# A change to a kernel

A Trainium2 kernel in raw Bass. Each change is traced through the code before it is run; then its result is given, and at the end why.

## The inputs

From the reference program:

~~~python
kernel_name = 'mk_rec_standalone_d1_rec_r8_1b6151'
~~~

The reference program's inputs, by name, type and shape:

~~~text
r_user_dense: float32 [1024, 25]
r_user_id: int32 [1024]
r_item_id: int32 [1024]
r_item_category: int32 [1024]
r_item_dur_bkt: int32 [1024]
r_item_dense: float32 [1024, 3]
r_history_seq: int32 [1024, 200]
L0_rec_user_W: float32 [25000, 64]
L0_rec_item_W: float32 [62500, 64]
L0_rec_cat_W: float32 [1000, 16]
L0_rec_dur_W: float32 [20, 8]
L0_rec_hist_W: float32 [62501, 64]
L0_rec_aW0: float32 [256, 64]
L0_rec_ab0: float32 [64]
L0_rec_aW1: float32 [64, 32]
L0_rec_ab1: float32 [32]
L0_rec_aW2: float32 [32, 1]
L0_rec_ab2: float32 [1]
L0_rec_mW0: float32 [244, 256]
L0_rec_mb0: float32 [256]
L0_rec_mW1: float32 [256, 128]
L0_rec_mb1: float32 [128]
L0_rec_mW2: float32 [128, 1]
L0_rec_mb2: float32 [1]
~~~

## The kernel

This version passes the check below. Parts that the changes do not touch are left out, as marked.

~~~python
from contextlib import ExitStack
import concourse.bass as bass
from concourse import mybir
ACT = mybir.ActivationFunctionType
ALU = mybir.AluOpType
AX = mybir.AxisListType
F32 = mybir.dt.float32
I32 = mybir.dt.int32
U32 = mybir.dt.uint32
def build_recommender(
    nc, user_dense, user_id, item_id, item_category, item_dur_bkt, item_dense, history_seq,
    user_W, item_W, cat_W, dur_W, hist_W, aW0, ab0, aW1, ab1, aW2, ab2,
    mW0, mb0, mW1, mb1, mW2, mb2, out,
):
    P = 128
    BATCH, HISTORY = history_seq.shape
    TILES = BATCH // P
    D = hist_W.shape[1]
    LAST = hist_W.shape[0] - 1
    LAST_KEY = float(-LAST)
    A0, A1 = aW0.shape[1], aW1.shape[1]
    UNIT = 8
    SLOTS = 2
    HALF = UNIT // 2
    N = HALF * P
    BLOCK = SLOTS * UNIT
    BLOCKS = -(-HISTORY // BLOCK)
    COLS = BLOCKS * BLOCK
    HEAD = 4
    LEAST = (HEAD - 1) * BLOCK
    REST_GROUP = 3
    REST_GROUPS = -(-(BLOCKS - HEAD) // REST_GROUP)
    REST_START = HEAD * BLOCK
    C_DIM, DUR_DIM = cat_W.shape[1], dur_W.shape[1]
    UD, ID = user_dense.shape[1], item_dense.shape[1]
    X_UD = 2 * D
    X_ID = X_UD + UD
    X_POOL = X_ID + ID
    X_DIM = X_POOL + D
    X_IDS = X_DIM
    M0, M1 = mW0.shape[1], mW1.shape[1]
    X_HI = X_DIM - P
    CD_AT = -(-X_HI // 32) * 32
    CD = C_DIM + DUR_DIM
    X_K = CD_AT + CD
    LAG = 2
    CAT_CHUNKS = -(-cat_W.shape[0] // P)
    CHUNKS = CAT_CHUNKS + 1
    MASKED = -1000000000.0
    def per_row(ap):
        if len(ap.shape) == 1:
            return ap.rearrange("(p t) -> p t", t=TILES)
        return ap.rearrange("(p t) n -> p t n", t=TILES)
    ctx = ExitStack()
    with ctx:
        def sb(name, shape, dt=F32):
            return ctx.enter_context(nc.sbuf_tensor(name, shape, dt))
        def bank(name):
            return ctx.enter_context(nc.psum_tensor(name, [P, N], F32))
        def sem(name):
            return ctx.enter_context(nc.semaphore(name))
        def slot_sems(name):
            return [sem(f"{name}_{s}") for s in range(SLOTS)]
# ... lines 64 to 93 left out
        wa = sb("wa", [D, A0])
        wb = sb("wb", [D, A0])
        wd = sb("wd", [D, A0])
        w0 = sb("w0", [2 * D, A0])
        w_item = sb("w_item", [D, 2 * A0])
        b0 = sb("b0", [2 * A0, 1])
        w1 = sb("w1", [2 * A0, 2 * A1])
        b1 = sb("b1", [2 * A1, 1])
        w2 = sb("w2", [2 * A1, 2])
        b2 = sb("b2", [P, 1])
        mw0_lo = sb("mw0_lo", [P, M0])
        mw0_hi = sb("mw0_hi", [X_K, M0])
# ... lines 106 to 108 left out
        mbias1 = sb("mbias1", [M1, 1])
        mbias2 = sb("mbias2", [P, 1])
        last_row = sb("last_row", [P, D])
        item_term = sb("item_term", [2 * A0, TILES * P])
        feat = sb("feat", [P, 2, SLOTS, UNIT, 2 * D])
        featT = sb("featT", [2 * D, SLOTS, 2 * N])
        h0 = sb("h0", [2 * A0, SLOTS, N])
        h1 = sb("h1", [2 * A1, SLOTS, N])
        SCORE_COLS = 2 * COLS + UNIT
        scores = sb("scores", [P, SCORE_COLS])
# ... lines 119 to 134 left out
        x_rows = sb("x_rows", [P, TILES, D + UD + ID])
# ... lines 136 to 145 left out
        m1 = sb("m1", [M1, P])
        neg_mbias2 = sb("neg_mbias2", [P, 1])
        z_slots = sb("z_slots", [P, TILES + LAG])
        z = z_slots[:, LAG:]
# ... lines 150 to 166 left out
        history_loaded = sem("history_loaded")
        attention_weights_loaded = sem("attention_weights_loaded")
        mlp_loaded = sem("mlp_loaded")
        weights_cleared = sem("weights_cleared")
        identity_step = sem("identity_step")
        mlp_cleared = sem("mlp_cleared")
# ... lines 173 to 181 left out
        pick_step = sem("pick_step")
        features_picked = sem("features_picked")
        items_landed = sem("items_landed")
        users_landed = sem("users_landed")
        fold_step = sem("fold_step")
        cleared = sem("cleared")
# ... lines 188 to 224 left out
        sort_step = sem("sort_step")
        dve_passed = sem("dve_passed")
        block_sorted = sem("block_sorted")
        pool_step = sem("pool_step")
# ... lines 229 to 233 left out
        history_pooled = sem("history_pooled")
        x_taken = sem("x_taken")
        diagonals_ready = sem("diagonals_ready")
        x_transposed = sem("x_transposed")
        xT_copied = sem("xT_copied")
        one_hot_ready = sem("one_hot_ready")
        cd_summed = sem("cd_summed")
        cd_copied = sem("cd_copied")
        last_x_transposed = sem("last_x_transposed")
        last_xT_copied = sem("last_xT_copied")
        m0_summed = sem("m0_summed")
        m0_ready = sem("m0_ready")
        m1_summed = sem("m1_summed")
        m1_ready = sem("m1_ready")
        m2_summed = sem("m2_summed")
        z_ready = sem("z_ready")
        sigmoid_step = sem("sigmoid_step")
        exp_z = sem("exp_z")
        unsort_step = sem("unsort_step")
        out_stored = sem("out_stored")
        block = ctx.enter_context(nc.Block())
        def blocks_of(columns):
            return (columns + (BLOCK - 1)) >> 4
        block_registers = {}
        def block_at(eng, group, n):
            eng.reg_mov(block_registers[eng], eng.snap(group * REST_GROUP + n + HEAD))
            return eng.snap(block_registers[eng], min_val=HEAD, max_val=BLOCKS - 1)
        def item_of(t):
            return x_slots[:, bass.ds(t + LAG, 1), 0:D]
        def columns_of(eng, t):
            return eng.value_load(needed[0:1, bass.ds(t, 1)], min_val=0, max_val=HISTORY)
        def own_columns_of(eng, t):
            return eng.value_load(own_most[0:1, bass.ds(t, 1)], min_val=0, max_val=HISTORY)
        MLP_LOADS = 16 * (12 + M0 // P)
        ATTENTION_LOADS = 16 * 14
        @block.sync
        def _(sp):
            sp.dma_start(ids[:, 1, :], per_row(user_id)).then_inc(user_ids_loaded, 16)
            sp.dma_start(history[:, :, :], per_row(history_seq)).then_inc(history_loaded, 16)
            sp.wait_ge(mlp_cleared, 1)
            full = cat_W.shape[0] // P
            for dst, src in (
                (cd_rows[:, 0:full, 0:C_DIM], cat_W[0:full * P, :].rearrange("(c p) n -> p c n", p=P)),
                (cd_rows[0:cat_W.shape[0] - full * P, full, 0:C_DIM], cat_W[full * P:, :]),
                (cd_rows[0:dur_W.shape[0], CAT_CHUNKS, C_DIM:CD], dur_W),
                (mw0_lo[:, :], mW0[0:P, :]), (mw0_hi[0:X_HI, :], mW0[P + CD:, :]), (mw0_hi[CD_AT:X_K, :], mW0[P:P + CD, :]),
                (mw1[:, :, :], mW1.rearrange("(c p) n -> p c n", p=P)), (mw2[:, :], mW2),
                *((mbias0[:, m:m + 1], mb0[m * P:(m + 1) * P].rearrange("(p a) -> p a", a=1)) for m in range(M0 // P)),
                (mbias1[:, :], mb1.rearrange("(p a) -> p a", a=1)),
                (mbias2[:, :], mb2.rearrange("(p a) -> p a", a=1).broadcast_to([P, 1])),
                (x_rows[:, :, D:D + UD], per_row(user_dense)),
                (x_rows[:, :, D + UD:], per_row(item_dense)),
            ):
                sp.dma_start(dst, src).then_inc(mlp_loaded, 16)
            base = sp.alloc_register("sp_blocks")
            sp.reg_mov(base, 1)
            blocks_now = sp.alloc_register("sp_blocks_now")
            landed_count = [[sp.alloc_register(f"sp_landed_{b}_{s}") for s in range(SLOTS)] for b in range(2)]
            filled_count = [sp.alloc_register(f"sp_filled_{s}") for s in range(SLOTS)]
            for register in (*landed_count[0], *landed_count[1], *filled_count):
                sp.reg_mov(register, 0)
            sp.wait_ge(attention_weights_loaded, ATTENTION_LOADS)
            sp.wait_ge(needed_ready, 1)
            def gathered(b, s, columns):
                sp.reg_add(landed_count[b][s], landed_count[b][s], 16 * columns)
            def pass_on(b, s):
                sp.wait_ge(landed[b][s], landed_count[b][s])
                sp.sem_inc(rows_ready[s], 1)
            def pass_on_block(b):
                for s in range(SLOTS):
                    gathered(b, s, UNIT)
                    pass_on(b, s)
            def fill(g, s, start):
                sp.wait_ge(hist_kept[s], g)
                sp.wait_ge(transposed_hi[s], g)
                sp.sem_inc(sp_passed, 1)
                sp.dma_start(feat[:, (HEAD - 1) & 1, s, start:UNIT, 0:D],
                             last_row[:, :].unsqueeze(1).broadcast_to([P, UNIT - start, D])).then_inc(filled[s], 16)
                sp.reg_add(filled_count[s], filled_count[s], 16)
                sp.wait_ge(filled[s], filled_count[s])
                sp.sem_inc(sp_passed, 1)
            with sp.Fori(0, TILES) as t:
                columns = own_columns_of(sp, t)
# ... lines 317 to 348 left out
        def _(pool):
            nc.gpsimd.memset(w1[:, :], 0.0).then_inc(weights_cleared, 1)
            nc.gpsimd.memset(w2[:, :], 0.0).then_inc(weights_cleared, 1)
            nc.gpsimd.memset(identity[:, :], 0.0).then_inc(identity_step, 1)
            pool.wait_ge(identity_step, 1)
# ... lines 354 to 361 left out
            for t in range(TILES):
                pool.indirect_dma_start(
                    x_rows[:, t, 0:D], None, user_W,
                    bass.IndirectOffsetOnAxis(ap=ids_clamped[:, 1, t:t + 1], axis=0),
                ).then_inc(users_landed, 16)
            nc.gpsimd.memset(keys_sorted[:, :, :], LAST_KEY).then_inc(cleared, 1)
            pool.wait_ge(ids_step, 2)
# ... lines 369 to 373 left out
            def buffers_free(s, count):
                pool.wait_ge(hist_kept[s], count)
                pool.wait_ge(transposed_hi[s], count)
                pool.sem_inc(pool_passed, 1)
            def gather(b, s, columns, index):
                for k in columns:
                    pool.indirect_dma_start(
                        feat[:, b, s, k, 0:D], None, hist_W,
                        bass.IndirectOffsetOnAxis(ap=index[:, s * UNIT + k:s * UNIT + k + 1], axis=0),
                    ).then_inc(landed[b][s], 16)
# ... lines 384 to 400 left out
                        gather(v & 1, s, range(UNIT), index_head[:, v, :])
                pool.reg_mov(after_odd, 1)
                def gather_columns(start):
                    s, k = divmod(start, UNIT)
                    if k == 0:
                        buffers_free(s, before + (HEAD - 1))
                    gather((HEAD - 1) & 1, s, [k], index_head[:, HEAD - 1, :])
                    if start < BLOCK - 1:
                        with pool.If(columns > LEAST + start + 1):
                            gather_columns(start + 1)
                with pool.If(columns > LEAST):
                    pool.reg_mov(blocks_now, HEAD)
                    pool.reg_mov(after_odd, 0)
                    pool.wait_ge(index_ready[HEAD - 1], t + 1)
                    gather_columns(0)
                    with pool.If(columns > REST_START):
                        with pool.Fori(HEAD, BLOCKS) as v:
                            with pool.If(columns > v * BLOCK):
                                pool.reg_add(rest_count, rest_count, 1)
                                pool.wait_ge(rest_index_ready, rest_count)
                                for s in range(SLOTS):
                                    buffers_free(s, before + v + 1)
                                    gather(0, s, range(UNIT), index_rest)
                        pool.reg_mov(blocks_now, pool.snap(blocks_of(columns)))
                        pool.reg_mov(after_odd, 1)
                pool.reg_add(base, base, blocks_now)
            pool.wait_ge(weights_ready, 1)
            two = slice(BLOCK, 3 * BLOCK)
            nc.gpsimd.tensor_tensor(weighted_two, hist[:, (TILES - 1) & 1, two, :],
                                    own_exp[:, two].unsqueeze(2).broadcast_to([P, 2 * BLOCK, D]), ALU.mult).then_inc(weighted_ready, 1)
        @block.scalar
        def _(act):
            for n, table_ids in ((0, item_id), (2, item_category), (3, item_dur_bkt)):
                act.dma_start(ids[:, n, :], per_row(table_ids)).then_inc(ids_loaded, 16)
            for counted in (*hist_kept, *copied_lo, *copied_hi, *relu0_done, *relu1_done, *scored,
                            x_taken, xT_copied, m0_ready, m1_ready, z_ready):
                act.sem_inc(counted, 1)
            for counted in hist_kept:
                act.sem_inc(counted, 1)
            loads = [
                (wa[:, :], aW0[0:D, :]), (wb[:, :], aW0[D:2 * D, :]), (w0[D:2 * D, :], aW0[2 * D:3 * D, :]),
                (wd[:, :], aW0[3 * D:4 * D, :]),
                (b2[:, :], ab2.rearrange("(p a) -> p a", a=1).broadcast_to([P, 1])),
                (last_row[:, :], hist_W[LAST:LAST + 1, :].broadcast_to([P, D])),
            ]
            for h in range(2):
                loads += [(b0[h * A0:(h + 1) * A0, :], ab0.rearrange("(p a) -> p a", a=1)),
                          (b1[h * A1:(h + 1) * A1, :], ab1.rearrange("(p a) -> p a", a=1))]
            for h in range(2):
                loads += [(w1[h * A0:(h + 1) * A0, h * A1:(h + 1) * A1], aW1),
                          (w2[h * A1:(h + 1) * A1, h:h + 1], aW2)]
            assert 16 * len(loads) == ATTENTION_LOADS
            for n, (dst, src) in enumerate(loads):
                if n == len(loads) - 4:
                    act.wait_ge(weights_cleared, 2)
                act.dma_start(dst, src).then_inc(attention_weights_loaded, 16)
            act.wait_ge(keys_step, 5)
            for t in range(TILES):
                last = nc.scalar.activation(signs[:, t, :], wrapped[:, t, :], ACT.Sign, scale=-1.0, bias=sign_bias[:, :],
                                            accum_out=sign_sums[:, t:t + 1])
            last.then_inc(signs_summed, 1)
            act.wait_ge(attention_weights_loaded, ATTENTION_LOADS)
            act.wait_ge(mlp_loaded, MLP_LOADS)
            nc.scalar.activation(neg_mbias2[:, :], mbias2[:, :], ACT.Copy, scale=-1.0).then_inc(sigmoid_step, 1)
            act.wait_ge(items_transposed, 2)
            nc.scalar.activation(itemT[:, N:2 * N], p_hi[0:D, :], ACT.Copy).then_inc(itemT_copied, 1)
            for c in range(2):
                act.wait_ge(item_term_summed, c + 1)
                nc.scalar.activation(item_term[:, c * N:(c + 1) * N], p_h0[c][:, :], ACT.Identity,
                                     bias=b0[:, :]).then_inc(item_term_ready, 1)
            act.wait_ge(last_transposed, 2)
            nc.scalar.activation(featT[:, 1, N:2 * N], p_hi[:, :], ACT.Copy).then_inc(last_copied_hi, 1)
            act.wait_ge(last_added, 2)
            nc.scalar.activation(h0[:, 1, :], h0[:, 1, :], ACT.Relu).then_inc(last_relu0, 1)
            act.wait_ge(last_l1, 1)
            nc.scalar.activation(h1[:, 1, :], p_h1[0:2 * A1, :], ACT.Relu, bias=b1[:, :]).then_inc(last_relu1, 1)
            act.wait_ge(users_landed, 16 * TILES)
            act.wait_ge(items_landed, 16 * TILES)
            act.wait_ge(needed_ready, 1)
            block_registers[act] = act.alloc_register("act_block")
            base = act.alloc_register("act_blocks")
            act.reg_mov(base, 1)
            late_at = act.alloc_register("act_late_scores")
            act.reg_mov(late_at, 2 * COLS)
            def relu1(s, g):
                act.wait_ge(layer2_done[s], g)
                act.wait_ge(layer1_done[s], g + 1)
                nc.scalar.activation(h1[:, s, :], p_h1[0:2 * A1, :], ACT.Relu, bias=b1[:, :]).then_inc(relu1_done[s], 1)
            def put_scores(s, g, at):
                act.wait_ge(layer2_done[s], g + 1)
                nc.scalar.activation(scores[:, bass.ds(at, UNIT)], p_score[:, s * UNIT:(s + 1) * UNIT], ACT.Identity,
                                     bias=b2[:, :]).then_inc(scored[s], 1)
            def exponentials(t):
                act.wait_ge(max_ready, t + 1)
                nc.scalar.activation(expd[:, :], tile_scores[:, :], ACT.Exp,
                                     bias=neg_max[:, :], accum_out=exp_sum[:, :]).then_inc(exp_ready, 1)
            def act_unit(t, v, g, s, b, between=lambda: None):
                act.wait_ge(rows_ready[s], g)
                nc.scalar.activation(
                    hist[:, bass.ds(t & 1, 1), bass.ds(v * BLOCK + s * UNIT, UNIT), :].rearrange("p a c d -> p (a c) d"),
                    feat[:, b, s, :, 0:D], ACT.Copy).then_inc(hist_kept[s], 1)
                act.wait_ge(transposed_lo[s], g + 1)
                nc.scalar.activation(featT[:, s, 0:N], p_lo[:, :], ACT.Copy).then_inc(copied_lo[s], 1)
                act.wait_ge(transposed_hi[s], g + 2)
                nc.scalar.activation(featT[:, s, N:2 * N], p_hi[:, :], ACT.Copy).then_inc(copied_hi[s], 1)
                relu1(1 - s, g)
                between()
                act.wait_ge(item_added[s], g + 1)
                nc.scalar.activation(h0[:, s, :], h0[:, s, :], ACT.Relu).then_inc(relu0_done[s], 1)
                if s == 0:
                    put_scores(1, g, act.snap(late_at, min_val=0, max_val=SCORE_COLS - UNIT))
                else:
                    put_scores(0, g, (t & 1) * COLS + v * BLOCK)
                    act.reg_mov(late_at, act.snap((t & 1) * COLS + v * BLOCK + UNIT))
            def take_x(t):
                if isinstance(t, int) and t == TILES:
                    act.wait_ge(history_pooled, t + 1)
                act.wait_ge(x_transposed, t + 1)
                nc.scalar.activation(x_now[:, D:2 * D].unsqueeze(1), x_slots[:, bass.ds(t, 1), 0:D], ACT.Copy)
                if isinstance(t, int) and t > TILES:
                    nc.scalar.activation(x_now[:, X_DIM:], x_slots[:, t, 2 * D:], ACT.Copy).then_inc(x_taken, 1)
                else:
                    nc.scalar.activation(x_now[:, X_POOL:].unsqueeze(1), x_slots[:, bass.ds(t, 1), D:], ACT.Copy).then_inc(x_taken, 1)
                act.wait_ge(x_taken, t + 2)
                act.sem_inc(act_passed, 1)
                for n in range(2):
                    ins = nc.scalar.activation(ids_diagonal[:, n, :], identity[:, :], ACT.Copy,
                                               scale=x_now[:, X_IDS + n:X_IDS + n + 1])
                ins.then_inc(diagonals_ready, 1)
            def copy_xT(t):
                act.wait_ge(m0_summed, t + 1)
                act.wait_ge(x_transposed, t + 2)
                if isinstance(t, int) and t > TILES:
                    act.wait_ge(one_hot_ready, t + 2)
                last = nc.scalar.activation(xT_lo[:, :], p_xT[0], ACT.Copy)
                if not (isinstance(t, int) and t > TILES):
                    last = nc.scalar.activation(xT_hi[0:X_HI, :], p_xT[1][0:X_HI, :], ACT.Copy)
                last.then_inc(xT_copied, 1)
            def copy_cd(t):
                act.wait_ge(cd_summed, t + 2)
                nc.scalar.activation(xT_hi[CD_AT:X_K, :], p_cd, ACT.Copy).then_inc(cd_copied, 1)
            def copy_last_xT():
                act.wait_ge(last_x_transposed, 1)
                nc.scalar.activation(xT_hi[0:X_HI, :], p_xT[1][0:X_HI, :], ACT.Copy).then_inc(last_xT_copied, 1)
            def relu_m0(t):
                act.wait_ge(m1_summed, t + 1)
                act.wait_ge(m0_summed, t + 2)
                for m in range(M0 // P):
                    ins = nc.scalar.activation(m0[:, m, :], p_m0[:, m * P:(m + 1) * P], ACT.Relu, bias=mbias0[:, m:m + 1])
                ins.then_inc(m0_ready, 1)
            def relu_m1(t):
                act.wait_ge(m2_summed, t + 1)
                act.wait_ge(m1_summed, t + 2)
                nc.scalar.activation(m1[:, :], p_m1, ACT.Relu, bias=mbias1[:, :]).then_inc(m1_ready, 1)
            def put_z(t):
                act.wait_ge(m2_summed, t + 2)
                nc.scalar.activation(z_slots[:, bass.ds(t, 1)], p_z, ACT.Copy).then_inc(z_ready, 1)
            mlp_steps = {(0, 0): take_x, (0, 1): copy_xT, (1, 0): copy_cd, (1, 1): relu_m0, (2, 0): relu_m1, (2, 1): put_z}
            with act.Fori(0, TILES) as t:
                columns = columns_of(act, t + 1)
                before = act.snap(base, min_val=1, max_val=TILES * BLOCKS + 1)
                act.wait_ge(history_pooled, t + 1)
                act.sem_inc(act_passed, 1)
                act.wait_ge(scores_reset, t + 1)
                act.sem_inc(act_passed, 1)
                for v in range(HEAD - 1):
                    for s in range(SLOTS):
# ... lines 568 to 595 left out
            put_z(TILES + 1)
            act.wait_ge(sigmoid_step, 1)
            act.wait_ge(z_ready, TILES + LAG + 1)
            nc.scalar.activation(z, z, ACT.Exp, scale=-1.0, bias=neg_mbias2[:, :]).then_inc(exp_z, 1)
        @block.tensor
        def _(pe):
            for counted in (*transposed_lo, *transposed_hi, *layer0_done, *layer1_done, *layer2_done,
                            x_transposed, cd_summed, m0_summed, m1_summed, m2_summed):
                pe.sem_inc(counted, 1)
            for counted in transposed_hi:
                pe.sem_inc(counted, 1)
            pe.wait_ge(identity_step, 2)
            pe.wait_ge(order_step, 8)
# ... lines 609 to 612 left out
            pe.wait_ge(items_landed, 16 * TILES)
            for c, dst in enumerate((p_lo, p_hi)):
                for k in range(HALF):
                    last = nc.tensor.transpose(dst[0:D, k * P:(k + 1) * P], x[:, c * HALF + k, 0:D], identity[:, :])
                last.then_inc(items_transposed, 1)
            pe.wait_ge(fold_step, 3)
# ... lines 619 to 622 left out
            pe.wait_ge(last_feat, 2)
            for c, dst in enumerate((p_lo, p_hi)):
                for k in range(HALF):
                    last = nc.tensor.transpose(dst[:, k * P:(k + 1) * P], last_unit[:, c * HALF + k, :], identity[:, :])
                last.then_inc(last_transposed, 1)
            pe.wait_ge(last_copied_lo, 1)
            pe.wait_ge(item_term_ready, 2)
            nc.tensor.matmul(p_h0[1][0:A0, :], w0[:, :], featT[:, 1, 0:N], start=True, stop=True)
            pe.wait_ge(last_copied_hi, 1)
            nc.tensor.matmul(p_h0[1][A0:2 * A0, :], w0[:, :], featT[:, 1, N:2 * N],
                             start=True, stop=True).then_inc(last_l0, 1)
            pe.wait_ge(last_relu0, 1)
            nc.tensor.matmul(p_h1[0:2 * A1, :], w1[:, :], h0[:, 1, :], start=True, stop=True).then_inc(last_l1, 1)
            pe.wait_ge(last_relu1, 1)
            for k in range(HALF):
                last = nc.tensor.matmul(p_score[:, k:UNIT:HALF], h1[:, 1, k * P:(k + 1) * P], w2[:, :],
                                        start=True, stop=True)
            last.then_inc(last_l2, 1)
            pe.wait_ge(last_scored, 1)
            pe.wait_ge(mlp_loaded, MLP_LOADS)
            pe.wait_ge(needed_ready, 1)
            block_registers[pe] = pe.alloc_register("pe_block")
            base = pe.alloc_register("pe_blocks")
            pe.reg_mov(base, 1)
            def layer1(s, g):
                pe.wait_ge(relu1_done[1 - s], g if s == 1 else g + 1)
                pe.wait_ge(relu0_done[s], g if s == 1 else g + 1)
                nc.tensor.matmul(p_h1[0:2 * A1, :], w1[:, :], h0[:, s, :], start=True, stop=True).then_inc(layer1_done[s], 1)
            def layer2(s, g):
                pe.wait_ge(scored[s], g)
                pe.wait_ge(relu1_done[s], g + 1)
                for k in range(HALF):
                    last = nc.tensor.matmul(p_score[:, s * UNIT + k:(s + 1) * UNIT:HALF],
                                            h1[:, s, k * P:(k + 1) * P], w2[:, :], start=True, stop=True)
                last.then_inc(layer2_done[s], 1)
# ... lines 658 to 675 left out
            def transpose_x(t):
                pe.wait_ge(one_hot_ready, t + 1)
                pe.wait_ge(xT_copied, t + 1)
                pe.wait_ge(features_picked, t + 1)
                pe.wait_ge(diagonals_ready, t + 1)
                nc.tensor.transpose(p_xT[0], x_now[:, 0:P], identity[:, :])
                if not (isinstance(t, int) and t > TILES):
                    nc.tensor.transpose(p_xT[1][0:X_HI, :], x_now[:, P:X_DIM], identity[:, :])
                for n in range(2):
                    last = nc.tensor.matmul(p_ids[:, n * P:(n + 1) * P], ones[:, :], ids_diagonal[:, n, :],
                                            start=True, stop=True)
                last.then_inc(x_transposed, 1)
            def sum_cd(t):
                pe.wait_ge(z_ready, t + 1)
                pe.wait_ge(one_hot_ready, t + 2)
                for c in range(CHUNKS):
                    last = nc.tensor.matmul(p_cd, cd_rows[:, c, :], one_hot[:, c, :], start=(c == 0), stop=(c == CHUNKS - 1))
                last.then_inc(cd_summed, 1)
            def transpose_last_x():
                pe.wait_ge(xT_copied, TILES + LAG + 1)
                pe.wait_ge(history_pooled, TILES + LAG)
                nc.tensor.transpose(p_xT[1][0:X_HI, :], x_now[:, P:X_DIM], identity[:, :]).then_inc(last_x_transposed, 1)
                pe.wait_ge(last_xT_copied, 1)
            def sum_m0(t):
                pe.wait_ge(m0_ready, t + 1)
                pe.wait_ge(xT_copied, t + 2)
                pe.wait_ge(cd_copied, t + 1)
                for m in range(M0 // P):
                    nc.tensor.matmul(p_m0[:, m * P:(m + 1) * P], mw0_lo[:, m * P:(m + 1) * P], xT_lo[:, :],
                                     start=True, stop=False)
                    last = nc.tensor.matmul(p_m0[:, m * P:(m + 1) * P], mw0_hi[:, m * P:(m + 1) * P], xT_hi[:, :],
                                            start=False, stop=True)
                last.then_inc(m0_summed, 1)
            def sum_m1(t):
                pe.wait_ge(m1_ready, t + 1)
                pe.wait_ge(m0_ready, t + 2)
                for m in range(M0 // P):
                    last = nc.tensor.matmul(p_m1, mw1[:, m, :], m0[:, m, :], start=(m == 0), stop=(m == M0 // P - 1))
                last.then_inc(m1_summed, 1)
            def sum_m2(t):
                pe.wait_ge(m1_ready, t + 2)
                nc.tensor.matmul(p_z, m1[:, :], mw2[:, :], start=True, stop=True).then_inc(m2_summed, 1)
# ... lines 718 to 750 left out
        def _(dve):
# ... lines 752 to 755 left out
            dve.sem_inc(pool_step, 3)
            nc.vector.memset(sign_bias[:, :], LAST - 0.5).then_inc(cleared, 1)
            for never_written, value in ((ones, 1.0), (masked, MASKED), (own_exp, 0.0), (pooled, 0.0), (scores, 0.0),
                                         (xT_hi, 0.0)):
# ... lines 760 to 804 left out
            nc.vector.tensor_tensor(beats[:, :, :], rank_by[:, :].unsqueeze(1).broadcast_to(by_row),
                                    rank_by[:, :].unsqueeze(2).broadcast_to(by_row), ALU.is_gt).then_inc(order_step, 1)
            dve.wait_ge(order_step, 4)
            nc.vector.tensor_reduce(rank[:, :], beats[:, :, :], op=ALU.add, axis=AX.X).then_inc(order_step, 1)
            dve.wait_ge(order_step, 5)
            dve.wait_ge(cleared, 9)
            nc.vector.tensor_tensor(row_of[:, LAG:LAG + TILES, :], rank[:, :].unsqueeze(1).broadcast_to(by_row),
                                    numbers[:, 1, :].unsqueeze(2).broadcast_to(by_row), ALU.is_equal).then_inc(order_step, 1)
            dve.wait_ge(order_step, 6)
            tile_rows = row_of[:, LAG:LAG + TILES, :]
# ... lines 815 to 827 left out
            def pick_keys(t):
                return nc.vector.tensor_tensor(picked, keys[:, :, :],
                                               row_of[:, bass.ds(t + LAG, 1), :].rearrange("p a r -> p (a r)").unsqueeze(2)
                                               .broadcast_to([P, TILES, HISTORY]), ALU.mult)
            def sum_keys(destination):
                return nc.vector.tensor_reduce(destination, picked.rearrange("p r c -> p c r"), op=ALU.add, axis=AX.X)
            def load_keys():
                return nc.vector.tensor_copy(unsorted[:, :], keys_next[:, :])
            def pick_features(t, picks):
                dve.wait_ge(x_transposed, t + 1)
                dve.wait_ge(pick_step, picks)
                dve.sem_inc(dve_passed, 1)
                products = picked_flat[:, 0:TILES * (D + UD + ID)].rearrange("p (r c) -> p r c", r=TILES)
                nc.vector.tensor_tensor(products, x_rows[:, :, :],
                                        row_of[:, bass.ds(t, 1), :].rearrange("p a r -> p (a r)").unsqueeze(2)
                                        .broadcast_to([P, TILES, D + UD + ID]), ALU.mult).then_inc(pick_step, 1)
                dve.wait_ge(pick_step, picks + 1)
                for destination, source in ((x_now[:, 0:D], products[:, :, 0:D]), (x_now[:, X_UD:X_POOL], products[:, :, D:])):
                    last = nc.vector.tensor_reduce(destination, source.rearrange("p r c -> p c r"), op=ALU.add, axis=AX.X)
                last.then_inc(features_picked, 1)
                dve.wait_ge(features_picked, t + 1)
                dve.sem_inc(pick_step, 1)
            found = top[:, :, :].rearrange("p s c -> p (s c)")
            def sort_block(t, v, sorted_before):
                dve.wait_ge(block_sorted, sorted_before)
                for s in range(SLOTS):
                    dve.wait_ge(sort_step, sorted_before * 4 + 2 * s)
                    dve.sem_inc(dve_passed, 1)
                    nc.vector.max(out=top[:, s, :], in_=unsorted[:, :]).then_inc(sort_step, 1)
                    dve.wait_ge(sort_step, sorted_before * 4 + 2 * s + 1)
                    dve.sem_inc(dve_passed, 1)
                    nc.vector.match_replace(out=unsorted[:, :], in_to_replace=top[:, s, :], in_values=unsorted[:, :],
                                            imm_value=LAST_KEY).then_inc(sort_step, 1)
                nc.vector.tensor_copy(keys_sorted[:, bass.ds(t + 1, 1), bass.ds(v * BLOCK, BLOCK)], found.unsqueeze(1))
            def index_block(destination):
                nc.vector.tensor_scalar(destination, found, -1.0, 0.0, ALU.mult, ALU.max).then_inc(block_sorted, 1)
            def index_head_block(v, sorted_before):
                index_block(index_head[:, v, :])
                dve.wait_ge(block_sorted, sorted_before + 1)
                dve.sem_inc(index_ready[v], 1)
            def index_rest_block(t, v):
                index_block(index_rest_sorted[:, bass.ds(t & 1, 1), bass.ds((v - HEAD) * BLOCK, BLOCK)]
                            .rearrange("p a c -> p (a c)"))
            def pool_block(t, v, pooled_before):
# ... lines 872 to 874 left out
                nc.vector.tensor_tensor(
                    weighted[:, :, :], hist[:, bass.ds(t & 1, 1), columns, :].rearrange("p a c d -> p (a c) d"),
                    own_exp[:, columns].unsqueeze(2).broadcast_to([P, BLOCK, D]), ALU.mult).then_inc(pool_step, 1)
                dve.wait_ge(pool_step, pooled_before * 3 + 1)
                nc.vector.tensor_reduce(part[:, :], weighted[:, :, :].rearrange("p c d -> p d c"), op=ALU.add,
# ... lines 880 to 882 left out
                dve.wait_ge(pool_step, pooled_before * 3 + 3)
                dve.sem_inc(dve_passed, 1)
            pick_keys(0).then_inc(keys_step, 1)
            dve.wait_ge(keys_step, 7)
# ... lines 887 to 900 left out
            dve.wait_ge(counts_step, 4)
            dve.wait_ge(attention_weights_loaded, ATTENTION_LOADS)
            nc.vector.tensor_tensor(w0[0:D, :], wa[:, :], wd[:, :], ALU.add).then_inc(fold_step, 1)
            for h in range(2):
                nc.vector.tensor_tensor(w_item[:, h * A0:(h + 1) * A0], wb[:, :], wd[:, :],
                                        ALU.subtract).then_inc(fold_step, 1)
            dve.wait_ge(items_transposed, 1)
            nc.vector.tensor_copy(itemT[:, 0:N], p_lo[0:D, :]).then_inc(itemT_copied, 1)
            last_rows = last_row[:, :].unsqueeze(1).broadcast_to([P, TILES, D])
            nc.vector.tensor_copy(last_unit[:, :, 0:D], last_rows).then_inc(last_feat, 1)
            dve.wait_ge(items_landed, 16 * TILES)
# ... lines 912 to 919 left out
            for h in range(2):
                part_rows = slice(h * A0, (h + 1) * A0)
                nc.vector.tensor_tensor(h0[part_rows, 1, :], p_h0[1][part_rows, :], item_term[part_rows, h * N:(h + 1) * N],
                                        ALU.add).then_inc(last_added, 1)
# ... lines 924 to 935 left out
            dve.wait_ge(last_l2, 1)
            nc.vector.tensor_scalar(last_score[:, :], p_score[:, 0:TILES], b2[:, :], None, ALU.add).then_inc(last_scored, 1)
            dve.wait_ge(last_scored, 1)
            block_registers[dve] = dve.alloc_register("dve_block")
# ... lines 940 to 945 left out
            TILE_STEPS = 8
            TILE_PICKS = 4
            def softmax(t, steps_before):
# ... lines 949 to 951 left out
                dve.wait_ge(tile_step, steps_before + 3)
                dve.sem_inc(dve_passed, 1)
                nc.vector.copy_predicated(tile_scores[:, :], padding[:, :], masked[:, :]).then_inc(tile_step, 1)
                dve.wait_ge(tile_step, steps_before + 4)
                nc.vector.tensor_reduce(neg_max[:, :], tile_scores[:, :], op=ALU.max, axis=AX.X, negate=True).then_inc(max_ready, 1)
                dve.wait_ge(exp_ready, t + 1)
                nc.vector.reciprocal(inv_sum[:, :], exp_sum[:, :]).then_inc(tile_step, 1)
                nc.vector.scalar_tensor_tensor(out=last_exp[:, :].unsqueeze(1), in0=tile_keys, scalar=LAST_KEY,
                                               in1=expd[:, :].unsqueeze(1), op0=ALU.is_le, op1=ALU.mult,
                                               accum_out=last_exp_sum[:, :]).then_inc(tile_step, 1)
                dve.wait_ge(tile_step, steps_before + 6)
                nc.vector.tensor_tensor(own_exp[:, 0:HISTORY], expd[:, :], last_exp[:, :], ALU.subtract).then_inc(tile_step, 1)
                nc.vector.tensor_scalar(pooled[:, :], last_row[:, :], last_exp_sum[:, :], None, ALU.mult).then_inc(tile_step, 1)
                dve.wait_ge(tile_step, steps_before + 8)
                dve.sem_inc(dve_passed, 1)
            def finish_pooling(t):
                nc.vector.tensor_scalar(x_slots[:, bass.ds(t, 1), D:2 * D], pooled[:, :].unsqueeze(1),
                                        inv_sum[:, :], None, ALU.mult).then_inc(history_pooled, 1)
            def dve_unit(t, g, s, b, between):
                dve.wait_ge(rows_ready[s], g)
                nc.vector.tensor_tensor(feat[:, b, s, :, D:2 * D], feat[:, b, s, :, 0:D],
                                        item_of(t).broadcast_to([P, UNIT, D]), ALU.mult).then_inc(product_ready[s], 1)
                between()
                dve.wait_ge(layer1_done[s], g + s)
                dve.wait_ge(layer0_done[s], g + 1)
                nc.vector.tensor_tensor(
                    h0[:, s, :].rearrange("p (k b) -> p k b", k=HALF), p_h0[s][:, :].rearrange("p (k b) -> p k b", k=HALF),
                    item_term[:, bass.ds(t * P, P)].unsqueeze(1).broadcast_to([P, HALF, P]),
                    ALU.add).then_inc(item_added[s], 1)
            def mark_ids(t):
                dve.wait_ge(cd_summed, t + 1)
                if isinstance(t, int) and t > TILES:
                    dve.wait_ge(x_transposed, t + 2)
                else:
                    dve.wait_ge(xT_copied, t + 2)
                nc.vector.tensor_tensor(one_hot[:, 0:CAT_CHUNKS, :], p_ids[:, 0:P].unsqueeze(1).broadcast_to([P, CAT_CHUNKS, P]),
                                        row_numbers[:, :].unsqueeze(2).broadcast_to([P, CAT_CHUNKS, P]), ALU.is_equal)
                nc.vector.tensor_tensor(one_hot[:, CAT_CHUNKS, :], p_ids[:, P:2 * P], row_numbers[:, 0:1].broadcast_to([P, P]),
                                        ALU.is_equal).then_inc(one_hot_ready, 1)
            columns_at = [dve.alloc_register(f"dve_columns_{name}") for name in ("before", "now", "next", "most")]
            dve.reg_mov(columns_at[0], 0)
            dve.reg_mov(columns_at[1], columns_of(dve, 1))
            dve.reg_mov(columns_at[2], columns_of(dve, 2))
            dve.reg_mov(columns_at[3], dve.value_load(needed_most[0:1, 0:1], min_val=0, max_val=HISTORY))
            with dve.Fori(0, TILES) as t:
                columns_before, columns, columns_next, columns_most = (
                    dve.snap(register, min_val=0, max_val=HISTORY) for register in columns_at)
                before = dve.snap(base, min_val=1, max_val=(TILES - 1) * BLOCKS + 1)
                sorted_before = dve.snap(before + blocks_of(columns))
                pooled_before = dve.snap(pooled_base, min_val=1, max_val=TILES * BLOCKS + 1)
                steps_before = dve.snap(t * TILE_STEPS)
                picks = dve.snap(t * TILE_PICKS + 2)
                dve.wait_ge(sort_step, sorted_before * 4)
                dve.wait_ge(pick_step, picks)
                load_keys().then_inc(tile_step, 1)
                nc.vector.tensor_copy(scores[:, bass.ds((t & 1) * COLS, COLS)],
                                      last_score[:, bass.ds(t, 1)].broadcast_to([P, COLS])).then_inc(scores_reset, 1)
                dve.wait_ge(tile_step, steps_before + 1)
                dve.sem_inc(dve_passed, 1)
                for v in range(HEAD - 1):
                    def sort_next():
                        sort_block(t + 1, v, sorted_before + v)
                        if v == 0:
                            pick_features(t, picks)
                        if v == 1:
                            mark_ids(t)
                        if v == 2:
                            dve.wait_ge(pick_step, picks + 2)
                            pick_keys(t + 2).then_inc(pick_step, 1)
                    def pool_last():
                        index_head_block(v, sorted_before + v)
                        if v == 0:
                            dve.wait_ge(scored[1], before + 1)
                            softmax(t, steps_before)
                        with dve.If(columns_before > v * BLOCK):
                            pool_block(t + 1, v, pooled_before + v)
                        if v == 2:
                            dve.wait_ge(pick_step, picks + 3)
                            sum_keys(keys_next[:, :]).then_inc(pick_step, 1)
# ... lines 1031 to 1035 left out
                with dve.If(columns_most > LEAST):
                    v = HEAD - 1
                    with dve.If(columns > LEAST):
                        def sort_next():
                            with dve.If(columns_next > LEAST):
                                sort_block(t + 1, v, sorted_before + v)
                        def pool_last():
                            with dve.If(columns_next > LEAST):
                                index_head_block(v, sorted_before + v)
                            with dve.If(columns_before > LEAST):
                                pool_block(t + 1, v, pooled_before + v)
# ... lines 1047 to 1050 left out
                    with dve.If(columns_most > REST_START):
                        with dve.Fori(0, REST_GROUPS) as group:
                            with dve.If(columns_most > group * (REST_GROUP * BLOCK) + REST_START):
                                with dve.Fori(0, REST_GROUP) as n:
                                    start = dve.snap((group * REST_GROUP + n) * BLOCK + REST_START)
                                    with dve.If(columns > start):
# ... lines 1057 to 1062 left out
                                        dve.wait_ge(rest_index_ready, rest_count)
                                        dve.sem_inc(dve_passed, 1)
                                        def sort_next():
                                            with dve.If(columns_next > start):
                                                sort_block(t + 1, v, sorted_before + v)
                                                index_rest_block(t + 1, v)
                                        def pool_last():
                                            with dve.If(columns_before > start):
                                                pool_block(t + 1, v, pooled_before + v)
                                        dve_unit(t, before + v, 0, 0, sort_next)
                                        dve_unit(t, before + v, 1, 0, pool_last)
                                    with dve.Else():
                                        with dve.If(columns_before > start):
                                            v = block_at(dve, group, n)
                                            pool_block(t + 1, v, pooled_before + v)
                                        dve.sem_inc(dve_passed, 1)
                finish_pooling(t + 1)
                dve.wait_ge(history_pooled, t + 2)
                dve.sem_inc(dve_passed, 1)
                dve.reg_add(base, base, dve.snap(blocks_of(columns)))
                dve.reg_add(pooled_base, pooled_base, dve.snap(blocks_of(columns_before)))
# ... lines 1084 to 1091 left out
            softmax(TILES, TILES * TILE_STEPS - 1)
            dve.sem_inc(weights_ready, 1)
            pool_block(TILES - 1, 0, pooled_before)
            mark_ids(TILES)
# ... lines 1096 to 1100 left out
            dve.wait_ge(pool_step, pooled_before * 3 + 9)
            dve.sem_inc(dve_passed, 1)
            mark_ids(TILES + 1)
            with dve.If(columns > LEAST):
# ... lines 1105 to 1114 left out
            dve.wait_ge(exp_z, 2)
            nc.vector.reciprocal(z, z).then_inc(sigmoid_step, 1)
            dve.wait_ge(sigmoid_step, 2)
            nc.vector.tensor_tensor(beats[:, :, :], z.unsqueeze(1).broadcast_to(by_row),
                                    tile_rows.rearrange("p t r -> p r t"), ALU.mult).then_inc(unsort_step, 1)
            dve.wait_ge(unsort_step, 1)
            nc.vector.tensor_reduce(scores_out[:, :], beats[:, :, :], op=ALU.add, axis=AX.X).then_inc(unsort_step, 1)
_INS = ['r_user_dense', 'r_user_id', 'r_item_id', 'r_item_category', 'r_item_dur_bkt', 'r_item_dense', 'r_history_seq',
# ... lines 1123 to 1125 left out
def kernel(**inputs):
# ... lines 1127 to 1132 left out
    for name in _INS:
        a = np.ascontiguousarray(inputs[name])
        arrays[f"in_{name}"] = a
        args.append(nc.dram_tensor(f"in_{name}", a.shape, _mybir.dt.from_np(a.dtype), kind="ExternalInput").ap())
    batch = inputs['r_history_seq'].shape[0]
    out = nc.dram_tensor("out_0", [batch], _mybir.dt.float32, kind="ExternalOutput").ap()
# ... lines 1139 to 1142 left out
~~~

## The check

Each version is built for the chip and then run in the instruction-level simulator with its race detector on. The run must end, and the outputs must be finite and agree with the reference within bounds. A version can fail by a data race, a semaphore race, a deadlock, NaN or inf, wrong values, a read of memory that it has not written, or a refusal by the build. The simulator fills memory that was never written with NaN and refuses most reads of bytes that still belong to an earlier tile.

## Change 1, to the kernel above

~~~diff
--- before.py
+++ after.py
@@ -270,6 +270,23 @@
         def _(sp):
             sp.dma_start(ids[:, 1, :], per_row(user_id)).then_inc(user_ids_loaded, 16)
             sp.dma_start(history[:, :, :], per_row(history_seq)).then_inc(history_loaded, 16)
+            loads = [
+                (wa[:, :], aW0[0:D, :]), (wb[:, :], aW0[D:2 * D, :]), (w0[D:2 * D, :], aW0[2 * D:3 * D, :]),
+                (wd[:, :], aW0[3 * D:4 * D, :]),
+                (b2[:, :], ab2.rearrange("(p a) -> p a", a=1).broadcast_to([P, 1])),
+                (last_row[:, :], hist_W[LAST:LAST + 1, :].broadcast_to([P, D])),
+            ]
+            for h in range(2):
+                loads += [(b0[h * A0:(h + 1) * A0, :], ab0.rearrange("(p a) -> p a", a=1)),
+                          (b1[h * A1:(h + 1) * A1, :], ab1.rearrange("(p a) -> p a", a=1))]
+            for h in range(2):
+                loads += [(w1[h * A0:(h + 1) * A0, h * A1:(h + 1) * A1], aW1),
+                          (w2[h * A1:(h + 1) * A1, h:h + 1], aW2)]
+            assert 16 * len(loads) == ATTENTION_LOADS
+            for n, (dst, src) in enumerate(loads):
+                if n == len(loads) - 4:
+                    sp.wait_ge(weights_cleared, 2)
+                sp.dma_start(dst, src).then_inc(attention_weights_loaded, 16)
             sp.wait_ge(mlp_cleared, 1)
             full = cat_W.shape[0] // P
             for dst, src in (
@@ -437,31 +454,12 @@
                 act.sem_inc(counted, 1)
             for counted in hist_kept:
                 act.sem_inc(counted, 1)
-            loads = [
-                (wa[:, :], aW0[0:D, :]), (wb[:, :], aW0[D:2 * D, :]), (w0[D:2 * D, :], aW0[2 * D:3 * D, :]),
-                (wd[:, :], aW0[3 * D:4 * D, :]),
-                (b2[:, :], ab2.rearrange("(p a) -> p a", a=1).broadcast_to([P, 1])),
-                (last_row[:, :], hist_W[LAST:LAST + 1, :].broadcast_to([P, D])),
-            ]
-            for h in range(2):
-                loads += [(b0[h * A0:(h + 1) * A0, :], ab0.rearrange("(p a) -> p a", a=1)),
-                          (b1[h * A1:(h + 1) * A1, :], ab1.rearrange("(p a) -> p a", a=1))]
-            for h in range(2):
-                loads += [(w1[h * A0:(h + 1) * A0, h * A1:(h + 1) * A1], aW1),
-                          (w2[h * A1:(h + 1) * A1, h:h + 1], aW2)]
-            assert 16 * len(loads) == ATTENTION_LOADS
-            for n, (dst, src) in enumerate(loads):
-                if n == len(loads) - 4:
-                    act.wait_ge(weights_cleared, 2)
-                act.dma_start(dst, src).then_inc(attention_weights_loaded, 16)
             act.wait_ge(keys_step, 5)
             for t in range(TILES):
                 last = nc.scalar.activation(signs[:, t, :], wrapped[:, t, :], ACT.Sign, scale=-1.0, bias=sign_bias[:, :],
                                             accum_out=sign_sums[:, t:t + 1])
             last.then_inc(signs_summed, 1)
             act.wait_ge(attention_weights_loaded, ATTENTION_LOADS)
-            act.wait_ge(mlp_loaded, MLP_LOADS)
-            nc.scalar.activation(neg_mbias2[:, :], mbias2[:, :], ACT.Copy, scale=-1.0).then_inc(sigmoid_step, 1)
             act.wait_ge(items_transposed, 2)
             nc.scalar.activation(itemT[:, N:2 * N], p_hi[0:D, :], ACT.Copy).then_inc(itemT_copied, 1)
             for c in range(2):
@@ -474,6 +472,8 @@
             nc.scalar.activation(h0[:, 1, :], h0[:, 1, :], ACT.Relu).then_inc(last_relu0, 1)
             act.wait_ge(last_l1, 1)
             nc.scalar.activation(h1[:, 1, :], p_h1[0:2 * A1, :], ACT.Relu, bias=b1[:, :]).then_inc(last_relu1, 1)
+            act.wait_ge(mlp_loaded, MLP_LOADS)
+            nc.scalar.activation(neg_mbias2[:, :], mbias2[:, :], ACT.Copy, scale=-1.0).then_inc(sigmoid_step, 1)
             act.wait_ge(users_landed, 16 * TILES)
             act.wait_ge(items_landed, 16 * TILES)
             act.wait_ge(needed_ready, 1)
@@ -988,6 +988,9 @@
                                         row_numbers[:, :].unsqueeze(2).broadcast_to([P, CAT_CHUNKS, P]), ALU.is_equal)
                 nc.vector.tensor_tensor(one_hot[:, CAT_CHUNKS, :], p_ids[:, P:2 * P], row_numbers[:, 0:1].broadcast_to([P, P]),
                                         ALU.is_equal).then_inc(one_hot_ready, 1)
+            dve.wait_ge(mlp_loaded, MLP_LOADS)
+            dve.wait_ge(users_landed, 16 * TILES)
+            dve.sem_inc(dve_passed, 1)
             columns_at = [dve.alloc_register(f"dve_columns_{name}") for name in ("before", "now", "next", "most")]
             dve.reg_mov(columns_at[0], 0)
             dve.reg_mov(columns_at[1], columns_of(dve, 1))
~~~

### Trace

1. Hunks in order.
 - Hunk 1 puts the 14 attention loads (wa, wb, w0 upper half, wd, b2, last_row, b0 and b1 twice, w1 and w2 twice) on the SP queue, with `sp.wait_ge(weights_cleared, 2)` before the last four, ahead of `sp.wait_ge(mlp_cleared, 1)`.
 - Hunk 2 removes the same loads and the weights_cleared wait from ACT, and removes the `mlp_loaded` wait and the neg_mbias2 copy from their early place.
 - Hunk 3 puts that wait and copy after last_relu1.
 - Hunk 4 adds DVE waits on mlp_loaded and users_landed, plus one dve_passed increment, before the DVE registers are loaded.

2. Count of the loads: 6 + 4 + 4 = 14, and 16 * 14 = 224 = ATTENTION_LOADS, so the assert holds. Every printed wait on attention_weights_loaded (SP, ACT, DVE) asks for the full 224. The Trainium skill (DMA: Bandwidth & Descriptors) says that only the full count proves that all data landed; no intermediate value is waited for, so sharing one semaphore is sound.

3. Do w1 and w2 still get their zeros before the blocks land? len(loads) - 4 = 10, so n = 10 is the first w1 load. The wait before it needs 2, and the only printed increments are the two Pool memsets of w1 and w2. Both are required, so the clears precede n = 10 through 13. ACT lost its wait but issues no such DMA any more.

4. Could SP now stick? The Pool memsets of w1 and w2 are its first instructions and have no wait in front. SP then reaches mlp_cleared as before. The lines that raise mlp_cleared are left out. The loads themselves wait for nothing but weights_cleared, so SP arrives at mlp_cleared without needing ACT or DVE. The user_id and history DMAs are still issued first.

5. Operands and names: each load is a plain fp32 DRAM to SBUF copy, without cast or transpose, which an SP DMA may do. ATTENTION_LOADS is bound before the SP block. In SP, `loads`, `n`, `h`, `dst` and `src` are local, and the later tuple loop rebinds dst and src itself. ACT's printed remainder never uses `loads`.

6. What did ACT's early mlp_loaded wait protect? Between the old and new places ACT reads p_hi, p_h0, b0, h0, p_h1 and b1. b0 and b1 are attention loads, covered by the 224 wait that stays. None comes from the MLP loads. mbias2 is read only after the moved wait, and the mbias0 and mbias1 reads come later still, in relu_m0 and relu_m1.

7. sigmoid_step: the moved copy raises it to 1, and ACT waits for 1 before the final Exp, which reads neg_mbias2. DVE's reciprocal raises it to 2 after exp_z, and DVE waits for 2. The copy remains ahead of the Exp in ACT's program, so one set of increments meets each wait.

8. Who leaned on the early wait at second hand? DVE waits for last_l2; PE raises it after last_relu1; ACT raised that after mlp_loaded. With the copy moved below last_relu1 this chain no longer carries mlp_loaded. The first DVE read of MLP data in print is pick_features(0) in trip t = 0, v = 0, reading `x_rows[:, :, :]`, whose columns D onward come from mlp_loaded DMAs. Its x_transposed wait at 1 is met by PE's initial sem_inc alone, so it orders nothing here.

9. The new DVE lines close this: `dve.wait_ge(mlp_loaded, MLP_LOADS)` and `dve.wait_ge(users_landed, 16 * TILES)` stand before `dve.Fori`. The first covers the dense columns, the second columns 0:D gathered by Pool. Both ask for the full count. Trips 1, middle and last follow in the same stream.

10. PE reads mw0, mw1, mw2 and cd_rows only after its own mlp_loaded wait, which is kept. Pool's printed code reads no MLP load. DVE lines 912-919 and 924-935 are left out; no printed line there touches an MLP buffer, and nothing is guessed.

11. Can the new DVE waits deadlock? mlp_loaded was already implied by last_l2 in the old order, so it never needed later DVE work. users_landed needs Pool's gathers, issued before Pool's keys_sorted clear and before Pool's loop; they need the clamped ids, made in DVE's setup. Nothing after the new wait feeds them. The extra dve_passed count has no printed waiter.

12. SP starts its loop after the same 224 and needed_ready waits, and fill reads last_row behind the former. The w0 halves (DMA to D:2D, DVE to 0:D) are disjoint, and PE's use follows the fold after 224.

13. Weighing: no fault is met in the printed lines. The riskiest access is DVE's read of x_rows in pick_features(0), which lost its chain through last_relu1 and is closed by the added `dve.wait_ge(mlp_loaded, MLP_LOADS)`. The remaining risk is an MLP read in the left-out DVE setup. The forecast is a pass.

Verdict before the run: it passes the check (chance of passing: 90 in 100).

### Result

The version passed the check.

## Why change 1 passed

A near version failed with a data race:

~~~text
RaceCondition: Single-core race (core 0)
READ(x_rows) without proper synchronization with prior op WRITE(x_rows) that updates mlp_loaded to 208, but this READ only waited on mlp_loaded >= 0. The prior op is SDMA packets on HWDGE queue of SP (qSPDynamicHW) engines 0,1,2,3,4,5,6,7,8,9,10,11,12,13,14,15 (#28 on engine 0).
Prior Instruction I-82 :  SP DMACopy out=[dt.float32@x_rows_set+64:[[736, 128], [92, 8], [1, 25]]] in=[dt.float32@in_r_user_dense_set:[[25, 1024], [1, 1], [1, 25]]] queue=qSPDynamicHW mode=Copy oob_is_err=True cce_op=AluOpType.bypass single_packet=False ant_dge_precooked=False  update:S[mlp_loaded]+=16
[cut]
~~~

From that version to this one:

~~~diff
--- before.py
+++ after.py
@@ -989,4 +989,7 @@
                 nc.vector.tensor_tensor(one_hot[:, CAT_CHUNKS, :], p_ids[:, P:2 * P], row_numbers[:, 0:1].broadcast_to([P, P]),
                                         ALU.is_equal).then_inc(one_hot_ready, 1)
+            dve.wait_ge(mlp_loaded, MLP_LOADS)
+            dve.wait_ge(users_landed, 16 * TILES)
+            dve.sem_inc(dve_passed, 1)
             columns_at = [dve.alloc_register(f"dve_columns_{name}") for name in ("before", "now", "next", "most")]
             dve.reg_mov(columns_at[0], 0)
~~~

The weak place is DVE's first read of `x_rows[:, :, :]` in `pick_features(0, picks)`. SP's DMAs write its dense columns and count on mlp_loaded.

In the kernel before the change, ACT waited for `MLP_LOADS` early, and last_relu1, last_l2 and DVE's `dve.wait_ge(last_l2, 1)` carried that order to DVE. Moving the ACT wait below last_relu1 cuts the chain. PE's own mlp_loaded wait does not replace it: `dve.wait_ge(x_transposed, t + 1)` asks for 1 at t = 0, which PE's opening `sem_inc` already supplies.

The near version lacks only the three added DVE lines. Its message names the user_dense DMA, which raises mlp_loaded to 208, and an x_rows read that had waited only for `mlp_loaded >= 0`. The reader's line is cut; it is likely the product in `pick_features`. That DMA is the last but one, so the full count is 208 + 16 = 224, and `dve.wait_ge(mlp_loaded, MLP_LOADS)` covers both dense DMAs before `dve.Fori`.

The deciding rule is the checker's, shown in the message: a read without proper synchronization with the prior write is reported; here that takes a wait on mlp_loaded, DVE's own or one carried to DVE through other engines' signals. The Trainium skill's DMA page adds that only the full count proves that the data landed.

On a chip. No chip run of this version is shown, and a pass in the simulator leaves that open.

The trace in hindsight. The forecast was right. Steps 8 and 9 decided it: the first traces the lost chain through last_relu1 and last_l2, the second names the wait that replaces it. The recounts hold: 14 attention loads make 224, and n = 10 is the first w1 load. Steps 4, 10 and 11 lean on left-out lines: who raises mlp_cleared, whether DVE's or PE's setup reads MLP data, and whether anything after the new wait feeds the user gathers. The pass settles these doubts for the simulator only. The near run bears on the mlp_loaded wait; whether the users_landed wait was also needed was not run alone.

To carry over. When a semaphore wait moves later on one engine, follow every signal that engine raised between the old and new places, and check that each engine relying on those signals is still ordered after the DMA's completion, for example by its own full-count wait or by another chain of signals from an engine that has passed that wait, before reading the DMA's data.
